# A change to a kernel

A Trainium2 kernel in raw Bass. Each change is traced through the code before it is run; then its result is given, and at the end why.

## The inputs

From the reference program:

~~~python
kernel_name = 'mk_recurrent_d1_jaxref_r8_1aa4d4'
_drawn_inputs = setup_inputs
def setup_inputs(seed: int=0):
    np.random.seed(seed)
    _w = jnp.asarray
    def _L0_attn_setup():
        import jax, jax.numpy as jnp
        import numpy as np
        DIM = 128
        DIM_HEADS = 128
        HEADS = 8
        DHEAD = DIM_HEADS // HEADS
        EPS = 1e-06
        def _l2norm(t, axis=-1):
            n = jnp.sqrt(jnp.sum(t * t, axis=axis, keepdims=True))
            return t / jnp.maximum(n, 1e-12)
        key = jax.random.key(seed)
        k1, k2, k3 = jax.random.split(key, 3)
        x = jax.random.normal(k1, (8, 512, DIM), dtype=jnp.float32)
        norm_weight = jnp.ones((DIM,), dtype=jnp.float32)
        w_qkv = jax.random.normal(k2, (3 * DIM_HEADS, DIM), dtype=jnp.float32) * (1.0 / np.sqrt(DIM))
        temperature = jnp.zeros((HEADS, 1, 1), dtype=jnp.float32)
        w_out = jax.random.normal(k3, (DIM, DIM_HEADS), dtype=jnp.float32) * (1.0 / np.sqrt(DIM_HEADS))
        return {'x': x, 'norm_weight': norm_weight, 'w_qkv': w_qkv, 'temperature': temperature, 'w_out': w_out}
    _L0_attn_in = _L0_attn_setup()
    def _L0_ffn_setup():
        import jax, jax.numpy as jnp
        import numpy as np
        B, S, D, E, F = (2, 256, 128, 8, 512)
        key = jax.random.key(seed)
        ks = jax.random.split(key, 4)
        return {'hidden_states': jax.random.normal(ks[0], (B, S, D), dtype=jnp.float32), 'Wr': jax.random.normal(ks[1], (D, E), dtype=jnp.float32) * (1.0 / np.sqrt(D)), 'W1': jax.random.normal(ks[2], (E, D, F), dtype=jnp.float32) * (1.0 / np.sqrt(D)), 'b1': jnp.zeros((E, F), dtype=jnp.float32), 'W2': jax.random.normal(ks[3], (E, F, D), dtype=jnp.float32) * (1.0 / np.sqrt(F)), 'b2': jnp.zeros((E, D), dtype=jnp.float32)}
    _L0_ffn_in = _L0_ffn_setup()
    _d = {'L0_attn_x': _L0_attn_in['x'], 'L0_attn_norm_weight': _L0_attn_in['norm_weight'], 'L0_attn_w_qkv': _L0_attn_in['w_qkv'], 'L0_attn_temperature': _L0_attn_in['temperature'], 'L0_attn_w_out': _L0_attn_in['w_out'], 'L0_ffn_Wr': _L0_ffn_in['Wr'], 'L0_ffn_W1': _L0_ffn_in['W1'], 'L0_ffn_b1': _L0_ffn_in['b1'], 'L0_ffn_W2': _L0_ffn_in['W2'], 'L0_ffn_b2': _L0_ffn_in['b2']}
    _x0 = _d['L0_attn_x']
    _d['L0_attn_x'] = jax.random.normal(jax.random.fold_in(jax.random.key(seed), 1), (2, 1024, 128), dtype=_x0.dtype)
    del _x0
    return _d
def setup_inputs(seed=0):
    import zlib
    import numpy as np
    out = dict(_drawn_inputs(seed))
    spreads = {'L0_attn_norm_weight': (1.0, 0.6),
     'L0_attn_temperature': (0.0, 2.0),
     'L0_ffn_b1': (0.0, 0.8),
     'L0_ffn_b2': (0.0, 0.8)}
    factors = {}
    for name, (base, spread) in spreads.items():
        noise = np.random.default_rng([zlib.crc32(name.encode()), seed]).standard_normal(out[name].shape)
        drawn = base * np.exp(spread * noise) if base else spread * noise
        out[name] = jnp.asarray(drawn.astype(out[name].dtype))
    for name, factor in factors.items():
        out[name] = (out[name] * factor).astype(out[name].dtype)
    return out
~~~

## The kernel

This version passes the check below. Parts that the changes do not touch are left out, as marked.

~~~python
from contextlib import ExitStack
import concourse.bass as bass
from concourse import mybir
F32 = mybir.dt.float32
F32R = mybir.dt.float32r
BF16 = mybir.dt.bfloat16
I32 = mybir.dt.int32
ALU = mybir.AluOpType
ACT = mybir.ActivationFunctionType
AX_X = mybir.AxisListType.X
At = bass.IndirectOffsetOnAxis
P = 128
NB = 2
NJ = 16
JB = NJ // NB
T = P * NJ
E = 8
F = 512
FC = F // P
NT = T // P + E - 1
DH = 16
SHIFT = 7
WARM_UP = 5
RING = 4
NORM_DVE = (2, 3, 4)
FLIGHT = 4
XT_RING = 6
EARLY = 2
MAT_TURN = 3
SHIFTED, RSTD, RA, RB, HALF_P = P, P + 1, P + 2, P + 3, P + 4
ROW = P + 8
LN_EPS = 1e-5
RMS_EPS = 1e-6
NORM_FLOOR = 1e-12
OUTSIDE = 1e30
SLOT_CUTS = (0, 5)
SLOTS_POOL = 14
BEFORE_RANK = 4
NOWHERE = 4 * T
def attention_of(turn):
    return [k for k in range(NT) if max(k + 1, MAT_TURN + k // 2) == turn]
def build(nc, x, norm_w, w_qkv, temperature, w_out, w_r, w1, b1, w2, b2, out):
    x_v = x.rearrange("b (p j) d -> b p j d", p=P)
    out_v = out.rearrange("b n d -> (b n) d")
    rows = nc.dram_tensor("token_rows", (T, ROW), F32).ap()
    rows_v = rows.rearrange("(b p j) r -> b p j r", b=NB, p=P)
    with ExitStack() as ctx:
        def sb(name, shape, dt=F32):
            return ctx.enter_context(nc.sbuf_tensor(name, shape, dt))
        def bank(name):
            return ctx.enter_context(nc.psum_tensor(name, [P, 512], F32))
        def sem(name):
            return ctx.enter_context(nc.semaphore(name))
# ... lines 54 to 56 left out
        before = sb("before", [P, P], BF16)
# ... lines 58 to 68 left out
        xe = sb("xe", [P, NJ, ROW])
# ... lines 70 to 81 left out
        shift = sb("shift", [P, 2, NJ])
        rs = sb("rs", [P, 2, NJ])
        rt = sb("rt", [P, 2, NJ])
        xr = sb("xr", [P, NJ, P])
# ... lines 86 to 91 left out
        below = sb("below", [P, NJ, E])
        expo = sb("expo", [P, NJ, E])
# ... lines 94 to 96 left out
        tiles_i = sb("tiles_i", [P, 2, E], I32)
# ... lines 98 to 107 left out
        token1 = sb("token1", [P, NT])
        from_row = sb("from_row", [P, NT], I32)
        to_row = sb("to_row", [P, NT], I32)
        et = sb("et", [P, NT, E - 1])
        ef = sb("ef", [P, NT])
        of_e = sb("of_e", [E, NT])
        e128_at = sb("e128_at", [1, NT], I32)
        e512_at = sb("e512_at", [1, NT], I32)
        b1t = sb("b1t", [P, FC, NT])
        wqkT = sb("wqkT", [P, 2 * P])
        woutT = sb("woutT", [P, P])
        gram = sb("gram", [P, NB, P])
        gw = sb("gw", [P, NB, 2 * P])
        prod = sb("prod", [P, NB, 2 * P])
# ... lines 122 to 136 left out
        xg = sb("xg", [P, NT, ROW])
# ... lines 138 to 142 left out
        w1r = [sb(f"w1r{i}", [P, F]) for i in range(RING)]
# ... lines 144 to 148 left out
        banks = [bank(f"bank{i}") for i in range(8)]
        hT_ps, xT_ps, y_ps, s_ps = banks[4:6], banks[6:8], (banks[0], banks[3]), banks[1:3]
        logits_ps = banks[4][:, 0:NJ * E].rearrange("p (j e) -> p j e", e=E)
        rank_ps = banks[5][:, 0:(NJ + 1) * E].rearrange("p (j e) -> p j e", e=E)
        wmean_ps, temp_ps = banks[6][:, 0:E], banks[6][:, E:E + 1]
        slots_ps = banks[6][:, 0:2 * NT].rearrange("p (g t) -> p g t", g=2)
        wT_ps = banks[7]
        gram_ps = banks[7][:, 0:NB * P].rearrange("p (b c) -> p b c", b=NB)
        gw_ps = banks[0][:, :].rearrange("p (b c) -> p b c", b=NB)
        sim_ps = banks[1][:, 0:NB * P].rearrange("p (b c) -> p b c", b=NB)
        norm_ps = banks[2][:, 0:NB * P + NB]
        b1_ps = banks[3][:, 0:FC * NT].rearrange("p (c t) -> p c t", c=FC)
        mid_ps = banks[3][:, 0:NB * P].rearrange("p (b c) -> p b c", b=NB)
        mat_ps = banks[2][:, 0:NB * P].rearrange("p (b c) -> p b c", b=NB)
        x_in = [sem(f"x_in{i}") for i in range(NJ // 4)]
        att_w_in = sem("att_w_in")
        wr_in = sem("wr_in")
        w1_in = [sem(f"w1_in{i}") for i in range(RING)]
        w2_in, b1_in, b2_in = sem("w2_in"), sem("b1_in"), sem("b2_in")
        rows_out = sem("rows_out")
        row_in = [sem(f"row_in{i}") for i in range(FLIGHT)]
        result_out = sem("result_out")
        pool_step, dve_step = sem("pool_step"), sem("dve_step")
        warm_ready, ident_ready, const_ready = sem("warm_ready"), sem("ident_ready"), sem("const_ready")
        var_ready, root_ready, rs_ready = sem("var_ready"), sem("root_ready"), sem("rs_ready")
        shift_ready = sem("shift_ready")
        wmean_done, wrc_ready, ln_ready = sem("wmean_done"), sem("wrc_ready"), sem("ln_ready")
        xT_tok_done, xT_tok_ready = sem("xT_tok_done"), sem("xT_tok_ready")
        xr_pool, xr_act = sem("xr_pool"), sem("xr_act")
        logits_done, below_ready, expo_ready = sem("logits_done"), sem("below_ready"), sem("expo_ready")
        chosen_ready, rank_done, tags_ready = sem("chosen_ready"), sem("rank_done"), sem("tags_ready")
        in_slot_ready, in_slot_pool, slots_done = sem("in_slot_ready"), sem("in_slot_pool"), sem("slots_done")
        ab_ready, in_tile_ready, id_tags_ready = sem("ab_ready"), sem("in_tile_ready"), sem("id_tags_ready")
        scalars_ready, from_ready, to_ready, tables_ready = (
            sem("scalars_ready"), sem("from_ready"), sem("to_ready"), sem("tables_ready"))
        b1t_done, b1t_ready = sem("b1t_done"), sem("b1t_ready")
        wT_done, wT_ready, temp_done = sem("wT_done"), sem("wT_ready"), sem("temp_done")
        gram_done, gram_ready, gw_done, gw_ready = sem("gram_done"), sem("gram_ready"), sem("gw_done"), sem("gw_ready")
        prod_ready, norm_done, n2_ready = sem("prod_ready"), sem("norm_done"), sem("n2_ready")
        nln_ready, nroot_ready, etemp_ready = sem("nln_ready"), sem("nroot_ready"), sem("etemp_ready")
        sim_ready, prob_ready, att_ready = sem("sim_ready"), sem("prob_ready"), sem("att_ready")
        mid_done, mid_ready, mat_done, mat_ready = sem("mid_done"), sem("mid_ready"), sem("mat_done"), sem("mat_ready")
        xn_ready, xT_done, xT_ready = sem("xn_ready"), sem("xT_done"), sem("xT_ready")
        xT_split, mat_split = sem("xT_split"), sem("mat_split")
        xT_early = sem("xT_early")
        xn_dve = sem("xn_dve")
        hT_done, gelu_ready = sem("hT_done"), sem("gelu_ready")
        s_done, s0_ready, s_ready = sem("s_done"), sem("s0_ready"), sem("s_ready")
        y_done, z_ready, tanh_ready = sem("y_done"), sem("z_ready"), sem("tanh_ready")
        q_done, u_done, o_ready = sem("q_done"), sem("u_done"), sem("o_ready")
        def need(eng, semaphore, value):
            if not isinstance(value, int) or value > 0:
                eng.wait_ge(semaphore, value)
        biases = b2s[:].rearrange("p e d -> p (e d)")
        w1_v = w1.rearrange("e d f -> (e d) f")
        def offsets(engine, table, most):
            return nc.values_load_multi_w_load_instructions(
                table[0:1, :], engines=[engine], min_val=0, max_val=most,
                skip_runtime_bounds_check_because="an expert is 0 to 7 by its construction")[1]
        block = ctx.enter_context(nc.Block())
        @block.sync
        def _(sp):
            for i in range(NJ // 4):
                j = i * 4 % JB
                sp.dma_start(xe[:, i * 4:(i + 1) * 4, 0:P], x_v[i * 4 // JB, :, j:j + 4, :]).then_inc(x_in[i], 16)
            sp.dma_start(wqkv[:], w_qkv.rearrange("(s o) c -> o s c", s=3)).then_inc(att_w_in, 16)
            sp.dma_start(wout[:], w_out).then_inc(att_w_in, 16)
            sp.dma_start(w2s[:].rearrange("f (e c d) -> f e c d", e=E, c=FC),
                         w2.rearrange("e (c f) d -> f e c d", c=FC)).then_inc(w2_in, 16)
            sp.dma_start(b1s[:], b1).then_inc(b1_in, 16)
            sp.dma_start(b2s[:], b2.partition_broadcast(P)).then_inc(b2_in, 16)
            sp.wait_ge(scalars_ready, 1)
            for b in range(NB):
                sp.dma_start(rows_v[b], xe[:, b * JB:(b + 1) * JB, :]).then_inc(rows_out, 16)
            sp.wait_ge(tables_ready, 1)
            row_off = offsets(mybir.EngineType.SP, e128_at, (E - 1) * P)
            for k in range(NT):
                need(sp, hT_done, k - RING + 1)
                sp.dma_start(w1r[k % RING][:], w1_v[bass.ds(row_off[k], P), :]).then_inc(w1_in[k % RING], 16)
        @block.gpsimd
        def _(pool):
            steps = [0]
            def link(ins):
                steps[0] += 1
                ins.then_inc(pool_step, 1)
                pool.wait_ge(pool_step, steps[0])
            g = nc.gpsimd
            g.memset(ones_bf[:], 1.0)
# ... lines 237 to 261 left out
            g.affine_select(out=hr, in_=ones[0:E, :].rearrange("p (h i) -> p h i", i=DH), compare_op=ALU.is_equal,
                            fill=0.0, base=0, pattern=[[-1, E], [0, DH]], channel_multiplier=1
                            ).then_inc(const_ready, 1)
            pool.wait_ge(rs_ready, 1)
            pool.wait_ge(shift_ready, 1)
            for j in range(0, NJ, 2):
                g.tensor_scalar(xr[:, j, :], xe[:, j, 0:P], rs[:, 1, j:j + 1], shift[:, 1, j:j + 1],
                                ALU.mult, ALU.add).then_inc(xr_pool, 1)
            pool.wait_ge(ab_ready, 1)
            for j in range(SLOTS_POOL, NJ):
                g.tensor_scalar(in_slot[:, j, :], slot_iota[:], ab_i[:, 1, j:j + 1], None, ALU.is_equal
                                ).then_inc(in_slot_pool, 1)
            pool.wait_ge(gw_ready, 1)
            for b in range(NB):
                g.tensor_tensor(prod[:, b, :], gw[:, b, :], wqkT[:], ALU.mult).then_inc(prod_ready, 1)
            pool.wait_ge(rows_out, 16 * NB)
            pool.wait_ge(from_ready, 1)
            for k in range(NT):
                if k >= FLIGHT:
                    pool.wait_ge(row_in[k % FLIGHT], 16 * (k // FLIGHT))
                g.indirect_dma_start(xg[:, k, :], None, rows, At(ap=from_row[:, k:k + 1], axis=0)
                                     ).then_inc(row_in[k % FLIGHT], 16)
            pool.wait_ge(to_ready, 1)
            for k in range(NT):
                pool.wait_ge(o_ready, k + 1)
                g.indirect_dma_start(out_v, At(ap=to_row[:, k:k + 1], axis=0), xg[:, k, 0:P], None,
                                     bounds_check=T - 1, oob_is_err=False).then_inc(result_out, 16)
            pool.wait_ge(result_out, 16 * NT)
        @block.vector
        def _(dve):
            v = nc.vector
            steps = [0]
            def link(ins):
                steps[0] += 1
                ins.then_inc(dve_step, 1)
                dve.wait_ge(dve_step, steps[0])
            def mark(ins):
                steps[0] += 1
                ins.then_inc(dve_step, 1)
                return steps[0]
            def after(count):
                dve.wait_ge(dve_step, count)
            for j in range(NJ):
                if j % 4 == 0:
                    dve.wait_ge(x_in[j // 4], 16)
                if j == 2:
                    dve.wait_ge(wmean_done, 1)
                    v.scalar_tensor_tensor(out=wrc[:], in0=wmean_ps, scalar=-1.0 / P, in1=wr[:],
                                           op0=ALU.mult, op1=ALU.add).then_inc(wrc_ready, 1)
                last = v.bn_stats(stats[:, j, :], xe[:, j, 0:P])
            link(last)
# ... lines 313 to 373 left out
            place_at = mark(v.tensor_tensor(place[:], rank_ps[:, 0:NJ, :], base[:].unsqueeze(1).to_broadcast([P, NJ, E]), ALU.add))
            after(et_at)
            et_at = mark(v.tensor_reduce(ef[:], et[:], AX_X, ALU.add))
            after(place_at)
            place_at = mark(v.tensor_tensor(place[:], place[:], chosen[:, 0:NJ, :], ALU.mult))
            after(et_at)
            v.tensor_scalar(e128_at[:], ef[0:1, :], float(P), None, ALU.mult)
            after(place_at)
            with nc.allow_low_precision(reason="sums of whole numbers below 2**24, and int32 holds them"):
                place_at = mark(v.tensor_reduce(pos_i[:], place[:], AX_X, ALU.add))
            v.tensor_scalar(e512_at[:], ef[0:1, :], float(F), None, ALU.mult)
            v.tensor_scalar(of_e[:], ef[0:E, :], own_e[:, 0:1], None, ALU.is_equal).then_inc(tables_ready, 1)
            after(place_at)
            v.tensor_scalar(ab_i[:, 0, :], pos_i[:], SHIFT, None, ALU.arith_shift_right)
            link(v.tensor_scalar(ab_i[:, 1, :], pos_i[:], P - 1, None, ALU.bitwise_and))
            v.tensor_copy(ab[:], ab_i[:]).then_inc(ab_ready, 1)
            dve.wait_ge(ab_ready, 1)
            v.tensor_tensor(in_tile[:], ab[:, 0, :].unsqueeze(2).to_broadcast([P, NJ, NT]),
                            tile_iota[:].unsqueeze(1).to_broadcast([P, NJ, NT]), ALU.is_equal).then_inc(in_tile_ready, 1)
            for lo, hi in zip(SLOT_CUTS, SLOT_CUTS[1:] + (SLOTS_POOL,)):
                v.tensor_tensor(in_slot[:, lo:hi, :], ab[:, 1, lo:hi].unsqueeze(2).to_broadcast([P, hi - lo, P]),
                                slot_iota[:].unsqueeze(1).to_broadcast([P, hi - lo, P]), ALU.is_equal
                                ).then_inc(in_slot_ready, 1)
                if lo == 0:
                    dve.wait_ge(in_tile_ready, 1)
                    v.tensor_tensor(tagged[:, :, 1, :], in_tile[:], id_j[:].unsqueeze(2).to_broadcast([P, NJ, NT]),
                                    ALU.mult).then_inc(tags_ready, 1)
            dve.wait_ge(slots_done, 1)
            link(v.tensor_copy(late[:], slots_ps[:, 1, :]))
            link(v.tensor_tensor(token1[:], late[:], slots_ps[:, 0, :], ALU.add))
            v.tensor_scalar(from_row[:], token1[:], -1.0, 0.0, ALU.add, ALU.max).then_inc(from_ready, 1)
            dve.wait_ge(norm_done, 1)
            v.tensor_scalar(n2[:], norm_ps, NORM_FLOOR * NORM_FLOOR, None, ALU.max).then_inc(n2_ready, 1)
            link(v.tensor_scalar(late[:], token1[:], 0.0, float(NOWHERE), ALU.is_equal, ALU.mult))
            link(v.tensor_tensor(token1[:], late[:], token1[:], ALU.add))
            v.tensor_scalar(to_row[:], token1[:], -1.0, None, ALU.add).then_inc(to_ready, 1)
            dve.wait_ge(n2_ready, 1)
            dve.wait_ge(nroot_ready, 1)
            link(v.scalar_tensor_tensor(out=nt_[:], in0=ni[:], scalar=-0.5, in1=ni[:], op0=ALU.mult, op1=ALU.mult))
# ... lines 413 to 420 left out
            link(v.tensor_tensor(sim[:], sim[:], head_gap[:].unsqueeze(1).to_broadcast([P, NB, P]), ALU.add))
            v.tensor_reduce(smin[:], sim[:], AX_X, ALU.min).then_inc(sim_ready, 1)
            dve.wait_ge(prob_ready, 1)
            link(v.reciprocal(pinv[:], psumA[:]))
# ... lines 425 to 427 left out
            def keep_xT(k):
                dve.wait_ge(xT_done, k + 1)
                need(dve, hT_done, k - XT_RING + 1)
                v.tensor_copy(xTs[k % XT_RING][:], xT_ps[k % 2][:, 0:P]).then_inc(xT_ready, 1)
            def normalise(k):
                dve.wait_ge(row_in[k % FLIGHT], 16 * (k // FLIGHT + 1))
                dve.wait_ge(xT_done, k - 1)
                v.tensor_scalar(xns[k % 2][:], xg[:, k, 0:P], xg[:, k, RSTD:RSTD + 1], xg[:, k, SHIFTED:SHIFTED + 1],
                                ALU.mult, ALU.add).then_inc(xn_dve, 1)
            def split_xT(k):
                if k < EARLY:
                    dve.wait_ge(xT_early, k + 1)
                else:
                    dve.wait_ge(xT_ready, k + 1 - EARLY)
                need(dve, s_done, k - RING + 1)
                kept, hi, lo = xTs[k % XT_RING], xT_hi[k % RING], xT_lo[k % RING]
                link(v.tensor_copy(hi[:], kept[:]))
                v.tensor_tensor(lo[:], kept[:], hi[:], ALU.subtract).then_inc(xT_split, 1)
            def attention(k):
                dve.wait_ge(s0_ready, k + 1)
                row = xg[:, bass.ds(k, 1), :].rearrange("p a r -> p (a r)")
                acc = sg[:, bass.ds(k, 1), :].rearrange("p a r -> p (a r)")
                v.scalar_tensor_tensor(out=acc, in0=s_ps[k % 2][:, P:2 * P], scalar=row[:, RB:RB + 1], in1=acc,
                                       op0=ALU.mult, op1=ALU.add).then_inc(s_ready, 1)
            def ffn_out(k, odd):
                dve.wait_ge(y_done, k + 1)
                v.tensor_tensor(zs[odd][:], y_ps[odd][:, 0:P], biases[:, bass.ds(b_off[k], P)], ALU.add).then_inc(z_ready, 1)
            def gate(k, odd):
                dve.wait_ge(tanh_ready, k + 1)
                need(dve, u_done, k - RING + 1)
                v.scalar_tensor_tensor(out=qs[k % RING][:], in0=th[odd][:], scalar=1.0, in1=zs[odd][:],
                                       op0=ALU.add, op1=ALU.mult).then_inc(q_done, 1)
            def times_attention(k):
                acc = sg[:, bass.ds(k, 1), :].rearrange("p a r -> p (a r)")
                dve.wait_ge(q_done, k + 1)
                dve.wait_ge(s_ready, k + 1)
                need(dve, o_ready, k)
                v.tensor_tensor(us[:], qs[k % RING][:], acc, ALU.mult).then_inc(u_done, 1)
            def add_x(k):
                row = xg[:, bass.ds(k, 1), :].rearrange("p a r -> p (a r)")
                dve.wait_ge(u_done, k + 1)
                v.tensor_tensor(row[:, 0:P], us[:], row[:, 0:P], ALU.add).then_inc(o_ready, 1)
            def turn(i, odd):
                def on(k):
                    return 0 <= k < NT
                if i + 3 in NORM_DVE:
                    normalise(i + 3)
                if EARLY <= i + 2 < NT:
                    keep_xT(i + 2)
                for k in attention_of(i - 1):
                    attention(k)
                if on(i - 2):
                    gate(i - 2, odd)
                for k in attention_of(i - 1):
                    times_attention(k)
                    add_x(k)
                for k in attention_of(i + 1):
                    split_xT(k)
                if on(i - 1):
                    ffn_out(i - 1, 1 - odd)
            dve.wait_ge(b2_in, 16)
            dve.wait_ge(tables_ready, 1)
            b_off = offsets(mybir.EngineType.DVE, e128_at, (E - 1) * P)
            normalise(2)
            turn(0, 0)
            turn(1, 1)
            dve.wait_ge(mat_ready, 1)
            link(v.tensor_copy(mat_hi[:], mat[:]))
            v.tensor_tensor(mat_lo[:], mat[:], mat_hi[:], ALU.subtract).then_inc(mat_split, 1)
            for i in range(2, NT + 2):
                turn(i, i % 2)
        @block.scalar
        def _(act):
# ... lines 501 to 505 left out
            for g4 in range(4):
                act.wait_ge(xT_tok_done, g4 + 1)
                a.activation(xT[:, g4 * F:(g4 + 1) * F], banks[g4][:], ACT.Copy).then_inc(xT_tok_ready, 1)
            act.wait_ge(var_ready, 1)
            a.activation(root[:], v12[:], ACT.Ln).then_inc(ln_ready, 1)
            act.wait_ge(ln_ready, 1)
            a.activation(root[:], root[:], ACT.Exp, scale=-0.5).then_inc(root_ready, 1)
            act.wait_ge(wT_done, 1)
            act.wait_ge(att_w_in, 64)
            a.activation(wqkT[:], wT_ps[:, 0:2 * P], ACT.Copy, scale=nw[:, 0:1])
            a.activation(woutT[:], wT_ps[:, 2 * P:3 * P], ACT.Copy).then_inc(wT_ready, 1)
            act.wait_ge(temp_done, 1)
            a.activation(etemp[:], temp_ps, ACT.Exp).then_inc(etemp_ready, 1)
            act.wait_ge(rs_ready, 1)
            act.wait_ge(shift_ready, 1)
            for j in range(1, NJ, 2):
                a.activation(xr[:, j, :], xe[:, j, 0:P], ACT.Identity, bias=shift[:, 1, j:j + 1],
                             scale=rs[:, 1, j:j + 1]).then_inc(xr_act, 1)
                if j == 3:
                    act.wait_ge(below_ready, 1)
                    a.activation(expo[:], below[:], ACT.Exp).then_inc(expo_ready, 1)
            act.wait_ge(gram_done, 1)
            a.activation(gram[:], gram_ps, ACT.Copy).then_inc(gram_ready, 1)
            act.wait_ge(gw_done, 1)
            a.activation(gw[:], gw_ps, ACT.Copy).then_inc(gw_ready, 1)
            act.wait_ge(in_tile_ready, 1)
            for b in range(NB):
                half = slice(b * JB, (b + 1) * JB)
                last = a.activation(tagged[:, half, 0, :], in_tile[:, half, :], ACT.Copy, scale=id_p[:, b:b + 1])
            last.then_inc(id_tags_ready, 1)
            act.wait_ge(n2_ready, 1)
            a.activation(ni[:], n2[:], ACT.Ln).then_inc(nln_ready, 1)
            act.wait_ge(nln_ready, 1)
            a.activation(ni[:], ni[:], ACT.Exp, scale=-0.5).then_inc(nroot_ready, 1)
            act.wait_ge(b1t_done, 1)
            a.activation(b1t[:], b1_ps, ACT.Copy).then_inc(b1t_ready, 1)
            def normalise(k, odd):
                act.wait_ge(row_in[k % FLIGHT], 16 * (k // FLIGHT + 1))
                need(act, xT_done, k - 1)
                a.activation(xns[odd][:], xg[:, k, 0:P], ACT.Identity, bias=xg[:, k, SHIFTED:SHIFTED + 1],
                             scale=xg[:, k, RSTD:RSTD + 1]).then_inc(xn_ready, 1)
            def attention(k):
                act.wait_ge(s_done, k + 1)
                a.activation(sg[:, bass.ds(k, 1), :].rearrange("p a r -> p (a r)"), s_ps[k % 2][:, 0:P], ACT.Copy,
                             scale=xg[:, bass.ds(k, 1), RA:RA + 1].rearrange("p a r -> p (a r)")
                             ).then_inc(s0_ready, 1)
            def gelu(k, odd, chunks):
                act.wait_ge(hT_done, k + 1)
                need(act, y_done, k - 1)
                for c in chunks:
                    last = a.activation(gs[odd][:, c * P:(c + 1) * P], hT_ps[odd][:, c * P:(c + 1) * P], ACT.Gelu,
                                        bias=b1t[:, c, k:k + 1])
                if c == FC - 1:
                    last.then_inc(gelu_ready, 1)
            def tanh(k, odd):
                act.wait_ge(z_ready, k + 1)
                need(act, q_done, k - 1)
                a.activation(th[odd][:], zs[odd][:], ACT.Tanh,
                             scale=xg[:, bass.ds(k, 1), HALF_P:HALF_P + 1].rearrange("p a r -> p (a r)")
                             ).then_inc(tanh_ready, 1)
            def turn(i, odd):
                def on(k):
                    return not isinstance(i, int) or 0 <= k < NT
                for k in attention_of(i - 1):
                    attention(k)
                if on(i + 3) and i + 3 not in NORM_DVE:
                    normalise(i + 3, 1 - odd)
                if on(i):
                    gelu(i, odd, range(FC // 2))
                if on(i - 2):
                    tanh(i - 2, odd)
                if on(i):
                    gelu(i, odd, range(FC // 2, FC))
            def keep_early(k):
                act.wait_ge(xT_done, k + 1)
                a.activation(xTs[k][:], xT_ps[k % 2][:, 0:P], ACT.Copy).then_inc(xT_early, 1)
            normalise(0, 0)
            normalise(1, 1)
            keep_early(0)
            keep_early(1)
            act.wait_ge(sim_ready, 1)
            for b in range(NB):
                last = a.activation(prob[:, b, :], sim[:, b, :], ACT.Exp, bias=smin[:, b:b + 1], scale=-1.0,
# ... lines 589 to 591 left out
            act.wait_ge(mid_done, 1)
            a.activation(mid[:], mid_ps, ACT.Copy).then_inc(mid_ready, 1)
            act.wait_ge(b1t_ready, 1)
            turn(0, 0)
# ... lines 596 to 601 left out
        def _(pe):
            t = nc.tensor
            pe.wait_ge(warm_ready, 1)
            def keep_warm(count, bank):
                for _ in range(count):
                    t.matmul(bank[:], ones_bf[:], warm_row[:], start=True, stop=True)
            keep_warm(5, banks[7])
            pe.wait_ge(ident_ready, 1)
            def transposes(g4):
                pe.wait_ge(x_in[g4], 16)
                for j in range(g4 * 4, g4 * 4 + 4):
                    last = t.transpose(banks[g4][:, (j % 4) * P:(j % 4 + 1) * P], xe[:, j, 0:P], ident[:])
                last.then_inc(xT_tok_done, 1)
            def logits(g4):
                pe.wait_ge(xT_tok_ready, g4 + 1)
                for j in range(g4 * 4, g4 * 4 + 4):
                    last = t.matmul(logits_ps[:, j, :], xT[:, j * P:(j + 1) * P], wrc[:], start=True, stop=True)
                if g4 == 3:
                    last.then_inc(logits_done, 1)
# ... lines 621 to 635 left out
            def grams(columns):
                for j in columns:
                    pe.wait_ge(xr_act if j % 2 else xr_pool, j // 2 + 1)
                    last = t.matmul(gram_ps[:, j // JB, :], xr[:, j, :], xr[:, j, :],
                                    start=(j % JB == 0), stop=(j % JB == JB - 1))
                if j == NJ - 1:
                    last.then_inc(gram_done, 1)
            pe.wait_ge(wT_ready, 1)
            grams(range(BEFORE_RANK))
            pe.wait_ge(chosen_ready, 1)
            t.matmul(rank_ps, before[:], chosen[:], start=True, stop=False, skip_group_check=True)
            for c in range(1, NJ + 1):
                last = t.matmul(rank_ps[:, c:, :], ones_bf[:], chosen[:, 0:NJ + 1 - c, :], start=False,
                                stop=(c == NJ), skip_group_check=True)
            last.then_inc(rank_done, 1)
            grams(range(BEFORE_RANK, NJ))
            pe.wait_ge(gram_ready, 1)
            for b in range(NB):
                done = t.matmul(gw_ps[:, b, :], gram[:, b, :], wqkT[:], start=True, stop=True)
            done.then_inc(gw_done, 1)
            pe.wait_ge(etemp_ready, 1)
            pe.wait_ge(tags_ready, 1)
            pe.wait_ge(id_tags_ready, 1)
            for j in range(NJ):
                if j == SLOT_CUTS[1]:
                    pe.wait_ge(gw_ready, 1)
                    for b in range(NB):
                        t.matmul(sim_ps[:, b, :], wqkT[:, 0:P], gw[:, b, P:2 * P], start=True, stop=True)
                if j in SLOT_CUTS:
                    pe.wait_ge(in_slot_ready, SLOT_CUTS.index(j) + 1)
                if j >= SLOTS_POOL:
                    pe.wait_ge(in_slot_pool, j - SLOTS_POOL + 1)
                last = t.matmul(slots_ps, in_slot[:, j, :], tagged[:, j, :, :], start=(j == 0), stop=(j == NJ - 1))
            last.then_inc(slots_done, 1)
            for b in range(NB):
                pe.wait_ge(prod_ready, b + 1)
                t.matmul(norm_ps[:, b * P:(b + 1) * P], ones[:], prod[:, b, P:2 * P], start=True, stop=True)
                last = t.matmul(norm_ps[:, NB * P + b:NB * P + b + 1], prod[:, b, 0:P], ones[:, 0:1],
                                start=True, stop=True)
            last.then_inc(norm_done, 1)
            pe.wait_ge(b1_in, 16)
            pe.wait_ge(tables_ready, 1)
            for c in range(FC):
                last = t.matmul(b1_ps[:, c, :], b1s[:, c * P:(c + 1) * P], of_e[:], start=True, stop=True)
            last.then_inc(b1t_done, 1)
            keep_warm(9, banks[5])
            def middle():
                pe.wait_ge(att_ready, 1)
                for b in range(NB):
                    last = t.matmul(mid_ps[:, b, :], att[:, b, :], woutT[:], start=True, stop=True)
                last.then_inc(mid_done, 1)
            def matrices():
                pe.wait_ge(mid_ready, 1)
                for b in range(NB):
                    last = t.matmul(mat_ps[:, b, :], wqkv[:, 2, :], mid[:, b, :], start=True, stop=True)
                last.then_inc(mat_done, 1)
            def wait_kept(k):
                if 0 <= k < EARLY:
                    pe.wait_ge(xT_early, k + 1)
                elif k >= EARLY:
                    pe.wait_ge(xT_ready, k + 1 - EARLY)
            def transpose_x(k, odd):
                if k in NORM_DVE:
                    pe.wait_ge(xn_dve, NORM_DVE.index(k) + 1)
                else:
                    pe.wait_ge(xn_ready, k + 1 - sum(n < k for n in NORM_DVE))
                wait_kept(k - 2)
                t.transpose(xT_ps[odd][:, 0:P], xns[odd][:], ident[:]).then_inc(xT_done, 1)
            def product1(k, odd):
                wait_kept(k)
                pe.wait_ge(w1_in[k % RING], 16 * (k // RING + 1))
                need(pe, gelu_ready, k - 1)
                for c in range(FC):
                    last = t.matmul(hT_ps[odd][:, c * P:(c + 1) * P], w1r[k % RING][:, c * P:(c + 1) * P],
                                    xTs[k % XT_RING][:], start=True, stop=True)
                last.then_inc(hT_done, 1)
            def attention(k):
                need(pe, s_ready, k - 1)
                pe.wait_ge(xT_split, k + 1)
                hi, lo = xT_hi[k % RING], xT_lo[k % RING]
                t.matmul(s_ps[k % 2][:, 0:NB * P], hi[:], mat_hi[:], start=True, stop=False)
                t.matmul(s_ps[k % 2][:, 0:NB * P], hi[:], mat_lo[:], start=False, stop=False)
                t.matmul(s_ps[k % 2][:, 0:NB * P], lo[:], mat_hi[:], start=False, stop=True).then_inc(s_done, 1)
            def product2(k, odd):
                pe.wait_ge(gelu_ready, k + 1)
                need(pe, z_ready, k - 1)
                for c in range(FC):
                    last = t.matmul(y_ps[odd][:, 0:P], gs[odd][:, c * P:(c + 1) * P], w2s[:, bass.ds(w_off[k] + c * P, P)],
                                    start=(c == 0), stop=(c == FC - 1))
                last.then_inc(y_done, 1)
            def turn(i, odd):
                def on(k):
                    return not isinstance(i, int) or 0 <= k < NT
                if on(i + 2):
                    transpose_x(i + 2, odd)
                if on(i + 1):
                    product1(i + 1, 1 - odd)
                for k in attention_of(i):
                    attention(k)
                if on(i - 1):
                    product2(i - 1, 1 - odd)
            pe.wait_ge(tables_ready, 1)
            w_off = offsets(mybir.EngineType.PE, e512_at, (E - 1) * F)
            turn(-2, 0)
            turn(-1, 1)
            product1(1, 1)
            middle()
            matrices()
            transpose_x(2, 0)
            pe.wait_ge(w2_in, 16)
# ... lines 746 to 749 left out
_INS = ['L0_attn_x', 'L0_attn_norm_weight', 'L0_attn_w_qkv', 'L0_attn_temperature', 'L0_attn_w_out',
        'L0_ffn_Wr', 'L0_ffn_W1', 'L0_ffn_b1', 'L0_ffn_W2', 'L0_ffn_b2']
_OUTS = [((2, 1024, 128), 'float32')]
def kernel(**inputs):
# ... lines 754 to 759 left out
    for name in _INS:
        a = _np.ascontiguousarray(inputs[name])
        arrays[f"in_{name}_dram"] = a
        args.append(nc.dram_tensor(f"in_{name}_dram", a.shape, _mybir.dt.from_np(a.dtype), kind="ExternalInput").ap())
    for i, (shape, dtype) in enumerate(_OUTS):
        dt = _mybir.dt.from_np(_np.dtype(dtype))
        args.append(nc.dram_tensor(f"out_{i}_dram", shape, dt, kind="ExternalOutput").ap())
# ... lines 767 to 771 left out
~~~

## The check

Each version is built for the chip and then run in the instruction-level simulator with its race detector on. The run must end, and the outputs must be finite and agree with the reference within bounds. A version can fail by a data race, a semaphore race, a deadlock, NaN or inf, wrong values, a read of memory that it has not written, or a refusal by the build. The simulator fills memory that was never written with NaN and refuses most reads of bytes that still belong to an earlier tile. The race detector takes semaphore waits and drains, with what follows from them, as order. Queue order serves between TensorE's matmuls and transposes, except in the row-tile case below; on another engine it does not order a compute instruction's write after an earlier compute instruction's read, whatever the distance. It also counts as data races, when nothing orders them, two engines on one PSUM bank and 32-partition quadrant, reads included; two matmuls from different row tiles of one tiling mode into one bank and quadrant; and two Pool instructions in which different Q7 cores both read or both write the same 16 partitions, the cores being counted from each operand's start partition. A wait on an engine's compute instruction covers its earlier compute instructions. Most reads of SBUF or PSUM bytes last written under another tensor's name are refused, padding included.

## Change 1, to the kernel above

~~~diff
--- before.py
+++ after.py
@@ -1,4 +1,4 @@
-from contextlib import ExitStack
+from contextlib import ExitStack, nullcontext
 import concourse.bass as bass
 from concourse import mybir
 F32 = mybir.dt.float32
@@ -17,6 +17,7 @@
 E = 8
 F = 512
 FC = F // P
+SURE = T // P + 1
 NT = T // P + E - 1
 DH = 16
 SHIFT = 7
@@ -34,8 +35,8 @@
 NORM_FLOOR = 1e-12
 OUTSIDE = 1e30
 SLOT_CUTS = (0, 5)
-SLOTS_POOL = 14
-BEFORE_RANK = 4
+SLOTS_POOL = 12
+BEFORE_RANK = 2
 NOWHERE = 4 * T
 def attention_of(turn):
     return [k for k in range(NT) if max(k + 1, MAT_TURN + k // 2) == turn]
@@ -111,8 +112,8 @@
         et = sb("et", [P, NT, E - 1])
         ef = sb("ef", [P, NT])
         of_e = sb("of_e", [E, NT])
-        e128_at = sb("e128_at", [1, NT], I32)
-        e512_at = sb("e512_at", [1, NT], I32)
+        e128_at = sb("e128_at", [1, NT + 1], I32)
+        e512_at = sb("e512_at", [1, NT + 1], I32)
         b1t = sb("b1t", [P, FC, NT])
         wqkT = sb("wqkT", [P, 2 * P])
         woutT = sb("woutT", [P, P])
@@ -153,7 +154,7 @@
         wmean_ps, temp_ps = banks[6][:, 0:E], banks[6][:, E:E + 1]
         slots_ps = banks[6][:, 0:2 * NT].rearrange("p (g t) -> p g t", g=2)
         wT_ps = banks[7]
-        gram_ps = banks[7][:, 0:NB * P].rearrange("p (b c) -> p b c", b=NB)
+        gram_ps = banks[3][:, 0:NB * P].rearrange("p (b c) -> p b c", b=NB)
         gw_ps = banks[0][:, :].rearrange("p (b c) -> p b c", b=NB)
         sim_ps = banks[1][:, 0:NB * P].rearrange("p (b c) -> p b c", b=NB)
         norm_ps = banks[2][:, 0:NB * P + NB]
@@ -168,6 +169,7 @@
         rows_out = sem("rows_out")
         row_in = [sem(f"row_in{i}") for i in range(FLIGHT)]
         result_out = sem("result_out")
+        late_result_out = [sem(f"late_result_out{k}") for k in range(SURE, NT)]
         pool_step, dve_step = sem("pool_step"), sem("dve_step")
         warm_ready, ident_ready, const_ready = sem("warm_ready"), sem("ident_ready"), sem("const_ready")
         var_ready, root_ready, rs_ready = sem("var_ready"), sem("root_ready"), sem("rs_ready")
@@ -184,7 +186,7 @@
         b1t_done, b1t_ready = sem("b1t_done"), sem("b1t_ready")
         wT_done, wT_ready, temp_done = sem("wT_done"), sem("wT_ready"), sem("temp_done")
         gram_done, gram_ready, gw_done, gw_ready = sem("gram_done"), sem("gram_ready"), sem("gw_done"), sem("gw_ready")
-        prod_ready, norm_done, n2_ready = sem("prod_ready"), sem("norm_done"), sem("n2_ready")
+        prod_pool, prod_dve, norm_done, n2_ready = sem("prod_pool"), sem("prod_dve"), sem("norm_done"), sem("n2_ready")
         nln_ready, nroot_ready, etemp_ready = sem("nln_ready"), sem("nroot_ready"), sem("etemp_ready")
         sim_ready, prob_ready, att_ready = sem("sim_ready"), sem("prob_ready"), sem("att_ready")
         mid_done, mid_ready, mat_done, mat_ready = sem("mid_done"), sem("mid_ready"), sem("mat_done"), sem("mat_ready")
@@ -205,6 +207,12 @@
             return nc.values_load_multi_w_load_instructions(
                 table[0:1, :], engines=[engine], min_val=0, max_val=most,
                 skip_runtime_bounds_check_because="an expert is 0 to 7 by its construction")[1]
+        def count_used(engine):
+            return nc.values_load_multi_w_load_instructions(
+                e128_at[0:1, NT:NT + 1], engines=[engine], min_val=0, max_val=NT,
+                skip_runtime_bounds_check_because="it is 16 to 23 by its construction")[1][0]
+        def if_used(eng, used, k):
+            return nullcontext() if k < SURE else eng.If(used > k)
         block = ctx.enter_context(nc.Block())
         @block.sync
         def _(sp):
@@ -223,8 +231,9 @@
             sp.wait_ge(tables_ready, 1)
             row_off = offsets(mybir.EngineType.SP, e128_at, (E - 1) * P)
             for k in range(NT):
-                need(sp, hT_done, k - RING + 1)
-                sp.dma_start(w1r[k % RING][:], w1_v[bass.ds(row_off[k], P), :]).then_inc(w1_in[k % RING], 16)
+                with if_used(sp, row_off[NT], k):
+                    need(sp, hT_done, k - RING + 1)
+                    sp.dma_start(w1r[k % RING][:], w1_v[bass.ds(row_off[k], P), :]).then_inc(w1_in[k % RING], 16)
         @block.gpsimd
         def _(pool):
             steps = [0]
@@ -272,8 +281,7 @@
                 g.tensor_scalar(in_slot[:, j, :], slot_iota[:], ab_i[:, 1, j:j + 1], None, ALU.is_equal
                                 ).then_inc(in_slot_pool, 1)
             pool.wait_ge(gw_ready, 1)
-            for b in range(NB):
-                g.tensor_tensor(prod[:, b, :], gw[:, b, :], wqkT[:], ALU.mult).then_inc(prod_ready, 1)
+            g.tensor_tensor(prod[:, 0, :], gw[:, 0, :], wqkT[:], ALU.mult).then_inc(prod_pool, 1)
             pool.wait_ge(rows_out, 16 * NB)
             pool.wait_ge(from_ready, 1)
             for k in range(NT):
@@ -282,11 +290,18 @@
                 g.indirect_dma_start(xg[:, k, :], None, rows, At(ap=from_row[:, k:k + 1], axis=0)
                                      ).then_inc(row_in[k % FLIGHT], 16)
             pool.wait_ge(to_ready, 1)
+            pool.wait_ge(tables_ready, 1)
+            used = count_used(mybir.EngineType.Pool)
             for k in range(NT):
-                pool.wait_ge(o_ready, k + 1)
-                g.indirect_dma_start(out_v, At(ap=to_row[:, k:k + 1], axis=0), xg[:, k, 0:P], None,
-                                     bounds_check=T - 1, oob_is_err=False).then_inc(result_out, 16)
-            pool.wait_ge(result_out, 16 * NT)
+                with if_used(pool, used, k):
+                    pool.wait_ge(o_ready, k + 1)
+                    g.indirect_dma_start(out_v, At(ap=to_row[:, k:k + 1], axis=0), xg[:, k, 0:P], None,
+                                         bounds_check=T - 1, oob_is_err=False
+                                         ).then_inc(result_out if k < SURE else late_result_out[k - SURE], 16)
+            pool.wait_ge(result_out, 16 * SURE)
+            for k in range(SURE, NT):
+                with if_used(pool, used, k):
+                    pool.wait_ge(late_result_out[k - SURE], 16)
         @block.vector
         def _(dve):
             v = nc.vector
@@ -377,11 +392,14 @@
             after(place_at)
             place_at = mark(v.tensor_tensor(place[:], place[:], chosen[:, 0:NJ, :], ALU.mult))
             after(et_at)
-            v.tensor_scalar(e128_at[:], ef[0:1, :], float(P), None, ALU.mult)
+            v.tensor_scalar(e128_at[:, 0:NT], ef[0:1, :], float(P), None, ALU.mult)
             after(place_at)
             with nc.allow_low_precision(reason="sums of whole numbers below 2**24, and int32 holds them"):
                 place_at = mark(v.tensor_reduce(pos_i[:], place[:], AX_X, ALU.add))
-            v.tensor_scalar(e512_at[:], ef[0:1, :], float(F), None, ALU.mult)
+            v.tensor_scalar(e512_at[:, 0:NT], ef[0:1, :], float(F), None, ALU.mult)
+            with nc.allow_low_precision(reason="a sum of small whole numbers, and int32 holds it"):
+                v.tensor_reduce(e128_at[:, NT:], tiles_i[0:1, 1, :], AX_X, ALU.add)
+                v.tensor_reduce(e512_at[:, NT:], tiles_i[0:1, 1, :], AX_X, ALU.add)
             v.tensor_scalar(of_e[:], ef[0:E, :], own_e[:, 0:1], None, ALU.is_equal).then_inc(tables_ready, 1)
             after(place_at)
             v.tensor_scalar(ab_i[:, 0, :], pos_i[:], SHIFT, None, ALU.arith_shift_right)
@@ -398,6 +416,8 @@
                     dve.wait_ge(in_tile_ready, 1)
                     v.tensor_tensor(tagged[:, :, 1, :], in_tile[:], id_j[:].unsqueeze(2).to_broadcast([P, NJ, NT]),
                                     ALU.mult).then_inc(tags_ready, 1)
+            dve.wait_ge(gw_ready, 1)
+            v.tensor_tensor(prod[:, 1, :], gw[:, 1, :], wqkT[:], ALU.mult).then_inc(prod_dve, 1)
             dve.wait_ge(slots_done, 1)
             link(v.tensor_copy(late[:], slots_ps[:, 1, :]))
             link(v.tensor_tensor(token1[:], late[:], slots_ps[:, 0, :], ALU.add))
@@ -473,21 +493,26 @@
                 if i + 3 in NORM_DVE:
                     normalise(i + 3)
                 if EARLY <= i + 2 < NT:
-                    keep_xT(i + 2)
-                for k in attention_of(i - 1):
-                    attention(k)
-                if on(i - 2):
-                    gate(i - 2, odd)
-                for k in attention_of(i - 1):
-                    times_attention(k)
-                    add_x(k)
+                    with if_used(dve, used, i + 2):
+                        keep_xT(i + 2)
+                with if_used(dve, used, i - 2):
+                    for k in attention_of(i - 1):
+                        attention(k)
+                    if on(i - 2):
+                        gate(i - 2, odd)
+                    for k in attention_of(i - 1):
+                        times_attention(k)
+                        add_x(k)
                 for k in attention_of(i + 1):
-                    split_xT(k)
+                    with if_used(dve, used, k):
+                        split_xT(k)
                 if on(i - 1):
-                    ffn_out(i - 1, 1 - odd)
+                    with if_used(dve, used, i - 1):
+                        ffn_out(i - 1, 1 - odd)
             dve.wait_ge(b2_in, 16)
             dve.wait_ge(tables_ready, 1)
             b_off = offsets(mybir.EngineType.DVE, e128_at, (E - 1) * P)
+            used = b_off[NT]
             normalise(2)
             turn(0, 0)
             turn(1, 1)
@@ -510,29 +535,29 @@
             a.activation(root[:], v12[:], ACT.Ln).then_inc(ln_ready, 1)
             act.wait_ge(ln_ready, 1)
             a.activation(root[:], root[:], ACT.Exp, scale=-0.5).then_inc(root_ready, 1)
+            act.wait_ge(rs_ready, 1)
+            act.wait_ge(shift_ready, 1)
+            for j in range(1, NJ, 2):
+                a.activation(xr[:, j, :], xe[:, j, 0:P], ACT.Identity, bias=shift[:, 1, j:j + 1],
+                             scale=rs[:, 1, j:j + 1]).then_inc(xr_act, 1)
+                if j == 9:
+                    act.wait_ge(below_ready, 1)
+                    a.activation(expo[:], below[:], ACT.Exp).then_inc(expo_ready, 1)
             act.wait_ge(wT_done, 1)
             act.wait_ge(att_w_in, 64)
             a.activation(wqkT[:], wT_ps[:, 0:2 * P], ACT.Copy, scale=nw[:, 0:1])
             a.activation(woutT[:], wT_ps[:, 2 * P:3 * P], ACT.Copy).then_inc(wT_ready, 1)
             act.wait_ge(temp_done, 1)
             a.activation(etemp[:], temp_ps, ACT.Exp).then_inc(etemp_ready, 1)
-            act.wait_ge(rs_ready, 1)
-            act.wait_ge(shift_ready, 1)
-            for j in range(1, NJ, 2):
-                a.activation(xr[:, j, :], xe[:, j, 0:P], ACT.Identity, bias=shift[:, 1, j:j + 1],
-                             scale=rs[:, 1, j:j + 1]).then_inc(xr_act, 1)
-                if j == 3:
-                    act.wait_ge(below_ready, 1)
-                    a.activation(expo[:], below[:], ACT.Exp).then_inc(expo_ready, 1)
             act.wait_ge(gram_done, 1)
             a.activation(gram[:], gram_ps, ACT.Copy).then_inc(gram_ready, 1)
-            act.wait_ge(gw_done, 1)
-            a.activation(gw[:], gw_ps, ACT.Copy).then_inc(gw_ready, 1)
             act.wait_ge(in_tile_ready, 1)
             for b in range(NB):
                 half = slice(b * JB, (b + 1) * JB)
                 last = a.activation(tagged[:, half, 0, :], in_tile[:, half, :], ACT.Copy, scale=id_p[:, b:b + 1])
             last.then_inc(id_tags_ready, 1)
+            act.wait_ge(gw_done, 1)
+            a.activation(gw[:], gw_ps, ACT.Copy).then_inc(gw_ready, 1)
             act.wait_ge(n2_ready, 1)
             a.activation(ni[:], n2[:], ACT.Ln).then_inc(nln_ready, 1)
             act.wait_ge(nln_ready, 1)
@@ -565,20 +590,27 @@
                              ).then_inc(tanh_ready, 1)
             def turn(i, odd):
                 def on(k):
-                    return not isinstance(i, int) or 0 <= k < NT
+                    return 0 <= k < NT
                 for k in attention_of(i - 1):
-                    attention(k)
+                    with if_used(act, used, k):
+                        attention(k)
                 if on(i + 3) and i + 3 not in NORM_DVE:
-                    normalise(i + 3, 1 - odd)
+                    with if_used(act, used, i + 3):
+                        normalise(i + 3, 1 - odd)
                 if on(i):
-                    gelu(i, odd, range(FC // 2))
+                    with if_used(act, used, i):
+                        gelu(i, odd, range(FC // 2))
                 if on(i - 2):
-                    tanh(i - 2, odd)
+                    with if_used(act, used, i - 2):
+                        tanh(i - 2, odd)
                 if on(i):
-                    gelu(i, odd, range(FC // 2, FC))
+                    with if_used(act, used, i):
+                        gelu(i, odd, range(FC // 2, FC))
             def keep_early(k):
                 act.wait_ge(xT_done, k + 1)
                 a.activation(xTs[k][:], xT_ps[k % 2][:, 0:P], ACT.Copy).then_inc(xT_early, 1)
+            act.wait_ge(tables_ready, 1)
+            used = count_used(mybir.EngineType.Activation)
             normalise(0, 0)
             normalise(1, 1)
             keep_early(0)
@@ -640,7 +672,7 @@
                                     start=(j % JB == 0), stop=(j % JB == JB - 1))
                 if j == NJ - 1:
                     last.then_inc(gram_done, 1)
-            pe.wait_ge(wT_ready, 1)
+            keep_warm(1, banks[0])
             grams(range(BEFORE_RANK))
             pe.wait_ge(chosen_ready, 1)
             t.matmul(rank_ps, before[:], chosen[:], start=True, stop=False, skip_group_check=True)
@@ -649,6 +681,7 @@
                                 stop=(c == NJ), skip_group_check=True)
             last.then_inc(rank_done, 1)
             grams(range(BEFORE_RANK, NJ))
+            pe.wait_ge(wT_ready, 1)
             pe.wait_ge(gram_ready, 1)
             for b in range(NB):
                 done = t.matmul(gw_ps[:, b, :], gram[:, b, :], wqkT[:], start=True, stop=True)
@@ -668,7 +701,7 @@
                 last = t.matmul(slots_ps, in_slot[:, j, :], tagged[:, j, :, :], start=(j == 0), stop=(j == NJ - 1))
             last.then_inc(slots_done, 1)
             for b in range(NB):
-                pe.wait_ge(prod_ready, b + 1)
+                pe.wait_ge((prod_pool, prod_dve)[b], 1)
                 t.matmul(norm_ps[:, b * P:(b + 1) * P], ones[:], prod[:, b, P:2 * P], start=True, stop=True)
                 last = t.matmul(norm_ps[:, NB * P + b:NB * P + b + 1], prod[:, b, 0:P], ones[:, 0:1],
                                 start=True, stop=True)
@@ -725,17 +758,21 @@
                 last.then_inc(y_done, 1)
             def turn(i, odd):
                 def on(k):
-                    return not isinstance(i, int) or 0 <= k < NT
+                    return 0 <= k < NT
                 if on(i + 2):
-                    transpose_x(i + 2, odd)
+                    with if_used(pe, used, i + 2):
+                        transpose_x(i + 2, odd)
                 if on(i + 1):
-                    product1(i + 1, 1 - odd)
-                for k in attention_of(i):
-                    attention(k)
-                if on(i - 1):
-                    product2(i - 1, 1 - odd)
+                    with if_used(pe, used, i + 1):
+                        product1(i + 1, 1 - odd)
+                with if_used(pe, used, i - 1):
+                    for k in attention_of(i):
+                        attention(k)
+                    if on(i - 1):
+                        product2(i - 1, 1 - odd)
             pe.wait_ge(tables_ready, 1)
             w_off = offsets(mybir.EngineType.PE, e512_at, (E - 1) * F)
+            used = w_off[NT]
             turn(-2, 0)
             turn(-1, 1)
             product1(1, 1)
~~~

### Trace

1. The hunks, in order.
- Constants: `SURE` = 17, `NT` = 23, `SLOTS_POOL` 14 to 12, `BEFORE_RANK` 4 to 2.
- `e128_at` and `e512_at` grow to `[1, 24]`.
- `gram_ps` moves from bank 7 to bank 3.
- New semaphores: six `late_result_out`; `prod_pool` and `prod_dve` replace `prod_ready`.
- New helpers `count_used` and `if_used`.
- SP: `w1r` loads for k ≥ 17 go under `If`.
- Pool: computes only `prod[:, 0]`; scatters are guarded; the final waits are split.
- DVE: column 23 of both tables is a sum over `tiles_i[0:1, 1, :]`; computes `prod[:, 1]` behind `gw_ready`; turns are guarded.
- ACT: the `xr` loop moves ahead of the `wqkT` copy, `expo` goes to j = 9, the `gw` copy moves after `id_tags_ready`; turns are guarded.
- PE: `keep_warm(1, banks[0])` replaces the `wT_ready` wait, which moves below the grams; `norm_ps` waits on the two new semaphores; turns are guarded.

2. Can `keep_warm(1, banks[0])` collide with ACT's read of bank 0? ACT reads `banks[g4]` and increments `xT_tok_ready`; `logits(g4)` waits `xT_tok_ready >= g4 + 1`. The calls to `logits` are left out (lines 621 to 635). If `logits(0)` stands there, bank 0 was read before the write. The next use, `gw_ps`, is a later TensorE matmul with `start=True`.

3. Can the first gram write to bank 3 overtake ACT's read of `banks[3]`? j = 0 waits only on `xr_pool >= 1`, which does not name ACT directly. `logits(3)` waits `xT_tok_ready >= 4`, which covers that read if its call precedes the grams; the call is unprinted. After ACT copies `gram_ps`, PE waits `gram_ready` before `gw_ps`, so the later `b1_ps` and `mid_ps` writes to bank 3 follow that read.

4. Accumulation. Group b = 0 opens at j = 0 with `start=True` and is interrupted after j = 1 by `rank_ps` in bank 5. The Trainium skill, "PSUM — Partial Sum Buffer", says a first matmul clears the bits of its own bank only, so bank 3 keeps its bits. Group b = 1 opens at j = 8, after group 0 ended at j = 7; the data stay.

5. Does the new ACT order form a cycle? ACT at j = 9 waits `below_ready`, which comes from DVE after the logits. PE's `grams(range(2))` needs `xr_pool` 1 and `xr_act` 1, both given before j = 9. `chosen_ready` comes from unprinted DVE lines; `expo_ready` still arrives without any PE step later than the logits. ACT then needs `gram_done`, `in_tile_ready` and `gw_done`. `in_tile_ready` follows `rank_done` on DVE and stands before DVE's `gw_ready` wait. `gw_done` needs `wT_ready` and `gram_ready`, both given earlier by ACT. PE's wait `gw_ready` at j = 5 is met, since ACT's copy needs only `in_tile_ready` and `gw_done`. DVE increments `in_slot_ready` twice (0:5, 5:12) and `tags_ready` before it waits `gw_ready`, so `slots_done` is reachable. Pool supplies j = 12..15, counts 1..4.

6. Bank 6 and bank 7 under the reorder. `slots_ps` overwrites `temp_ps` after `pe.wait_ge(etemp_ready, 1)`. Bank 7 is next written by `transpose_x(1, 1)`, after PE's `wT_ready` wait, which covers both ACT reads of `wT_ps`.

7. `prod[:, 1]` on DVE reads `gw` and `wqkT`, both SBUF from partition 0, a legal pair. `gw_ready` is an ACT increment later than the `wqkT` write, so one wait covers both. Pool writes the disjoint half `prod[:, 0]`. PE waits each semaphore at 1, and each has a single increment.

8. Column 23. Both `tensor_reduce` calls precede the instruction that increments `tables_ready`, and every loader waits for it: SP, DVE and PE as printed, Pool and ACT by new waits. The write of `tiles_i` is left out; `after(place_at)` covers every DVE instruction up to that mark. Whether row 1 holds tile counts is unprinted; the comment gives 16 to 23. `offsets` now loads 24 values with `max_val` 896 or 3584, and 23 lies inside both. `count_used` adds one load on two engines. The Trainium skill does not say how many registers an engine offers.

9. Run `attention_of`. `max(k + 1, 3 + k // 2)` gives k = 0, 1 → 3; k = 2, 3 → 4; k = 4 → 5; and k + 1 from there on. So `attention_of(i)` = [i − 1] for i ≥ 5. PE's block guarded by i − 1 holds tile i − 1 only; DVE's block guarded by i − 2 holds tile i − 2 only. For i = 23, DVE runs `keep_xT` never, tile 21, `split_xT` for `attention_of(24)` = [], and `ffn_out(22)`. For i = 24 the guard is 22, tile 22. Every guard for tile k reads `used > k`.

10. Take `used` = 20: tiles 0..19 run, 20..22 are skipped on all engines. Each wait for tile k names tile k or earlier: `hT_done >= k − 3` on SP, `xT_ready >= k − 1`, `s_ready >= k − 1`, `o_ready >= k`, `w1_in[k % 4] >= 16 * (k // 4 + 1)`. For k = 19: `w1_in[3] >= 80`, from loads 3, 7, 11, 15, 19. No wait depends on a skipped tile. With `used` = 16, tile 16 still runs unguarded, as a tile of `NOWHERE` rows dropped by `bounds_check`.

11. Could the `row_in` waits be met by different increments? The gathers stay unguarded. Gather k + 4 issues after `row_in >= 16 * (k // 4 + 1)`, the same waits as printed before the change; the consumer's value is reached only when gather k has fully landed, since Pool holds k + 4 until then.

12. Gathers 20..22 have no waiter when their tiles are skipped: Pool's own waits reach only gather 18 (k = 22 waits `row_in[2] >= 80`). Nothing else touches `xg[:, 20:23]` in that case, so no second access exists; the Trainium skill does not say how the end of a block treats such transfers.

13. Result semaphores. `result_out` receives 17 × 16 = 272 from tiles 0..16 and is waited at exactly 272. Each late tile has its own semaphore, incremented and waited under the same condition. The Trainium skill, "DMA: Bandwidth & Descriptors", warns that a shared count can pass early; here only the full total is awaited.

14. Weighing. No printed line gives a certain fault. The riskiest new access is the gram write into bank 3 against ACT's copy of `banks[3]`, closed by `pe.wait_ge(xT_tok_ready, g4 + 1)` in `logits(3)`, whose call is unprinted. Next come the unwaited gathers and the builder's handling of `If` and the extra loads, which no printed line decides. The forecast is a pass.

Verdict before the run: it passes the check (chance of passing: 62 in 100).

### Result

The version passed the check.

## Why change 1 passed

A near version failed with a semaphore race:

~~~text
SemaphoreRace: Pool (I-532) waits for semaphore $118 result_out >= 272, which can be met by Pool (I-417) (incremented it to 16), Pool (I-421) (incremented it to 32), Pool (I-425) (incremented it to 48), Pool (I-429) (incremented it to 64), Pool (I-433) (incremented it to 80), Pool (I-437) (incremented it to 96), Pool (I-441) (incremented it to 112), Pool (I-445) (incremented it to 128), Pool (I-449) (incremented it to 144), Pool (I-453) (incremented it to 160), Pool (I-457) (incremented it to 176), Pool (I-461) (incremented it to 192), Pool (I-465) (incremented it to 208), Pool (I-469) (incremented it to 224), Pool (I-473) (incremented it to 240), Pool (I-477) (incremented it to 256), Pool ( [cut]
~~~

From that version to this one:

~~~diff
--- before.py
+++ after.py
@@ -170,4 +170,5 @@
         row_in = [sem(f"row_in{i}") for i in range(FLIGHT)]
         result_out = sem("result_out")
+        late_result_out = [sem(f"late_result_out{k}") for k in range(SURE, NT)]
         pool_step, dve_step = sem("pool_step"), sem("dve_step")
         warm_ready, ident_ready, const_ready = sem("warm_ready"), sem("ident_ready"), sem("const_ready")
@@ -296,8 +297,10 @@
                     pool.wait_ge(o_ready, k + 1)
                     g.indirect_dma_start(out_v, At(ap=to_row[:, k:k + 1], axis=0), xg[:, k, 0:P], None,
-                                         bounds_check=T - 1, oob_is_err=False).then_inc(result_out, 16)
-            for k in range(SURE - 1, NT):
+                                         bounds_check=T - 1, oob_is_err=False
+                                         ).then_inc(result_out if k < SURE else late_result_out[k - SURE], 16)
+            pool.wait_ge(result_out, 16 * SURE)
+            for k in range(SURE, NT):
                 with if_used(pool, used, k):
-                    pool.wait_ge(result_out, 16 * (k + 1))
+                    pool.wait_ge(late_result_out[k - SURE], 16)
         @block.vector
         def _(dve):
~~~

The most fragile place is the completion count of the scatters. Their number now depends on `used`, since tiles 17 to 22 sit under `if_used`. The old `pool.wait_ge(result_out, 16 * NT)` could not stay.

The near version kept every scatter on `result_out` and looped `for k in range(SURE - 1, NT)` with `pool.wait_ge(result_out, 16 * (k + 1))`. Its first wait, k = 16, is 16 × 17 = 272, the value in the message. All scatters were issued before it, so when `used` exceeds 17 a guarded scatter, of tile 17 or later, could fill the count while an earlier one had not landed.

The rule stands in the Trainium skill, "DMA: Bandwidth & Descriptors": when DMAs in flight share a semaphore, a partial count can pass before a given DMA has landed; the full total is safe. The message applies that rule.

This version sends the increment to `result_out if k < SURE else late_result_out[k - SURE]`. Then `result_out` receives exactly 17 unguarded increments, and `pool.wait_ge(result_out, 16 * SURE)` is its full total. Each late tile has one increment and one wait of 16 under the same `used > k`. In the kernel before the change, the wait at 16 × 23 = 368 was likewise the full total. Behaviour on a chip: not run.

The trace in hindsight. Step 13 decided it: 17 × 16 = 272 awaited in full, one semaphore per late tile. Step 14 ranked the bank 3 write as riskiest, while the near version failed at `result_out`.

Step 9's values of `attention_of`, step 8's "every loader waits" and step 10's counts hold on recount.

Steps 2, 3, 5 and 8 rested on left-out lines (`logits` calls, `chosen_ready`, `tiles_i`). The pass settles, for the simulator, the bank 0 and bank 3 order, the build of `If` and the extra loads; the value of `used` in the run is not shown, and any gathers left unwaited as in step 12 raised nothing there.

To carry over. When a change makes some DMAs conditional, check that each wait on their completion semaphore counts every increment that is ordered neither after the wait nor after the increments that it counts; a smaller value on a shared semaphore can be met by a later DMA.
